# Layer-norm tail of the last row tile: where its third column part lives in PSUM, and the hand-offs among VectorE, ScalarE and GpSimd around it

A Trainium2 kernel in raw Bass, reviewed for correctness before it was run.

## The reference

~~~python
import numpy as np
import jax
import jax.numpy as jnp
def _softmax(x, axis=-1):
    return jax.nn.softmax(x, axis=axis)
def _gelu(x):
    return jax.nn.gelu(x, approximate=True)
def _silu(x):
    return jax.nn.silu(x)
def _sigmoid(x):
    return jax.nn.sigmoid(x)
def _layernorm(x, axis=-1, eps=1e-05):
    m = jnp.mean(x, axis=axis, keepdims=True)
    v = jnp.var(x, axis=axis, keepdims=True)
    return (x - m) / jnp.sqrt(v + eps)
def _scatter_add(tgt, idx, src, axis=0):
    return tgt.at[idx].add(src)
def _segment_sum(src, seg, n):
    return jax.ops.segment_sum(src, seg, n)
kernel_name = 'mk_cond_seq_d1_seqx_r2_b93546'
def setup_inputs(seed: int=0):
    np.random.seed(seed)
    _w = jnp.asarray
    def _rec_inputs():
        import jax
        import jax.numpy as jnp
        _rk = jax.random.key(seed)
        x = -1.528e-05 + 0.9999 * jax.random.normal(jax.random.fold_in(_rk, 1), (8, 512, 1024), jnp.float32)
        _lenS = 512 - jax.random.randint(jax.random.fold_in(_rk, 7), (8,), 0, max(1, 512 // 4) + 1, jnp.int32)
        _lenS2 = 512 - jax.random.randint(jax.random.fold_in(_rk, 8), (8,), 0, max(1, 512 // 4) + 1, jnp.int32)
        itok_B_1_2 = jax.random.randint(jax.random.fold_in(_rk, 11), (8,), 1, 3, jnp.int32)
        return (x, itok_B_1_2)
    x, itok_B_1_2 = _rec_inputs()
    def _L0_cond_setup():
        import jax, jax.numpy as jnp
        import numpy as np
        H = 1024
        K = 512
        R = 3
        B = 8
        S = 1024
        LN_EPS = 1e-05
        key = jax.random.key(seed)
        ks = jax.random.split(key, 8)
        sd_d = 1.0 / np.sqrt(H)
        sd_u = 1.0 / np.sqrt(K)
        return {'role': jax.random.randint(ks[0], (B,), 0, R), 'hidden_states': jax.random.normal(ks[1], (B, S, H), dtype=jnp.float32), 'W_down': jax.random.uniform(ks[2], (R, H, K), jnp.float32, -sd_d, sd_d), 'b_down': jax.random.uniform(ks[3], (R, K), jnp.float32, -sd_d, sd_d), 'W_up': jax.random.uniform(ks[4], (R, K, H), jnp.float32, -sd_u, sd_u), 'b_up': jax.random.uniform(ks[5], (R, H), jnp.float32, -sd_u, sd_u), 'gamma': jnp.ones((R, H), jnp.float32), 'beta': jnp.zeros((R, H), jnp.float32)}
    _L0_cond_all = _L0_cond_setup()
    _L0_cond_in = {k: v for k, v in _L0_cond_all.items() if k in ('W_down', 'b_down', 'W_up', 'b_up', 'gamma', 'beta')}
    del _L0_cond_all
    return {'x': x, 'itok_B_1_2': itok_B_1_2, 'L0_cond_W_down': _L0_cond_in['W_down'], 'L0_cond_b_down': _L0_cond_in['b_down'], 'L0_cond_W_up': _L0_cond_in['W_up'], 'L0_cond_b_up': _L0_cond_in['b_up'], 'L0_cond_gamma': _L0_cond_in['gamma'], 'L0_cond_beta': _L0_cond_in['beta']}
def reference(x, itok_B_1_2, L0_cond_W_down, L0_cond_b_down, L0_cond_W_up, L0_cond_b_up, L0_cond_gamma, L0_cond_beta):
    import jax
    import jax.numpy as jnp
    def _L0_cond_ref(role, hidden_states, W_down, b_down, W_up, b_up, gamma, beta):
        import jax, jax.numpy as jnp
        import numpy as np
        H = 1024
        K = 512
        R = 3
        B = 8
        S = 1024
        LN_EPS = 1e-05
        h = jnp.einsum('bsh,bhk->bsk', hidden_states, W_down[role]) + b_down[role][:, None, :]
        h = jax.nn.gelu(h, approximate=False)
        u = jnp.einsum('bsk,bkh->bsh', h, W_up[role]) + b_up[role][:, None, :]
        y = hidden_states + u
        mean = jnp.mean(y, axis=-1, keepdims=True)
        var = jnp.mean(jnp.square(y - mean), axis=-1, keepdims=True)
        yn = (y - mean) * jax.lax.rsqrt(var + LN_EPS)
        return yn * gamma[role][:, None, :] + beta[role][:, None, :]
    x = _L0_cond_ref(itok_B_1_2, x, L0_cond_W_down, L0_cond_b_down, L0_cond_W_up, L0_cond_b_up, L0_cond_gamma, L0_cond_beta)
    return x
_drawn_inputs = setup_inputs
def setup_inputs(seed=0):
    import zlib
    import numpy as np
    out = dict(_drawn_inputs(seed))
    spreads = {'L0_cond_gamma': (1.0, 0.2), 'L0_cond_beta': (0.0, 0.1)}
    factors = {'L0_cond_b_down': 8.0}
    for name, (base, spread) in spreads.items():
        noise = np.random.default_rng([zlib.crc32(name.encode()), seed]).standard_normal(out[name].shape)
        drawn = base * np.exp(spread * noise) if base else spread * noise
        out[name] = jnp.asarray(drawn.astype(out[name].dtype))
    for name, factor in factors.items():
        out[name] = (out[name] * factor).astype(out[name].dtype)
    return out
~~~

## The kernel before

This version failed with a data race:

~~~text
PsumBankConflict: PSUM bank conflict (core 0): Activation READ(up_ps) and the earlier DVE WRITE(up_ps) both use PSUM bank 7, partitions 0-31, and nothing orders them: the earlier instruction is DVE instruction #261 and engine Activation is only synchronized with DVE instructions through #260. Two engines may not access one 2048-byte PSUM bank within the same 32-partition quadrant at the same time, reads included and whether or not their bytes overlap (here partitions 0-127 on DVE and 0-127 on Activation): the bank is one single-ported RAM per partition and the hardware does not arbitrate. On trn2 the NEFF runs to completion and NRT reports TRAINIUM_NC_ERROR_TYPE_PSUM_COLLISION (NRT_EXEC_COMPLETED_WITH_ERR, code 1004), a colliding read can return corrupted data and a colliding Activation or DVE write is mostly dropped; measured for every pairing of a PE write, an Activation read or write and a DVE read or write in one block, clean across quadrants and across banks. Order the two with a semaphore wait, or put them on different banks. (neuron-cc's scheduler fences such pairs, in a pass concourse does not run; Tile serializes the accesses to each PSUM bank.)
[cut]
~~~

~~~python
from contextlib import ExitStack
import concourse.bass as bass
from concourse import mybir
P = 128
LN_EPS = 1e-05
ALU = mybir.AluOpType
ACT = mybir.ActivationFunctionType
F32 = mybir.dt.float32
BF16 = mybir.dt.bfloat16
F32R = mybir.dt.float32r
I32 = mybir.dt.int32
def bass_role_adapter_layernorm(
    nc: bass.Bass,
    x: bass.AP,
    xT: bass.AP,
    roles: bass.AP,
    W_down: bass.AP,
    b_down_cols: bass.AP,
    W_up: bass.AP,
    b_up: bass.AP,
    gamma: bass.AP,
    beta: bass.AP,
    out: bass.AP,
):
    B, S, H = x.shape
    R, _, K = W_down.shape
    HC = H // P
    KC = K // P
    NT = S // P
    NLOAD = 4
    CPL = HC // NLOAD
    BANK = 512
    HALVES = H // BANK
    WARM_UP = 11
    EARLY = 2 * P
    assert KC == NLOAD and S == BANK and K == BANK and HALVES == 2 and NT == 4 and CPL == 2
    with ExitStack() as ctx:
        def sb(name, shape, dt):
            return ctx.enter_context(nc.sbuf_tensor(name, shape, dt))
        def sem(name):
            return ctx.enter_context(nc.semaphore(name))
        x_stage = sb("x_stage", [P, NLOAD, CPL * S], F32)
        wd_stage = sb("wd_stage", [P, NLOAD, CPL * K], F32)
        wu_stage = sb("wu_stage", [P, KC, H], F32)
        x_hi = sb("x_hi", [P, NLOAD, CPL * S], F32R)
        x_lo = sb("x_lo", [P, NLOAD, CPL * S], F32R)
        wd_hi = sb("wd_hi", [P, NLOAD, CPL * K], F32R)
        wd_lo = sb("wd_lo", [P, NLOAD, CPL * K], F32R)
        wu_hi = sb("wu_hi", [P, KC, H], F32R)
        wu_lo = sb("wu_lo", [P, KC, H], F32R)
        h_full = sb("h_full", [P, KC, S], F32)
        h_hi = sb("h_hi", [P, KC, S], F32R)
        h_lo = sb("h_lo", [P, KC, S], F32R)
        rows = sb("rows", [P, NT, H], F32)
        b_up_row = sb("b_up_row", [P, H], F32)
        gamma_row = sb("gamma_row", [P, H], F32)
        beta_row = sb("beta_row", [P, H], F32)
        b_down_all = sb("b_down_all", [P, R * KC], F32)
        roles_sb = sb("roles_sb", [1, B], I32)
        row_sum = sb("row_sum", [P, NT], F32)
        neg_mean = sb("neg_mean", [P, NT], F32)
        neg_mean_scaled = sb("neg_mean_scaled", [P, NT], F32)
        part_sums = sb("part_sums", [P, 3], F32)
        first_mean = sb("first_mean", [P, 2], F32)
        neg_shift = sb("neg_shift", [P, 1], F32)
        first_var_eps = sb("first_var_eps", [P, 1], F32)
        two_var_eps = sb("two_var_eps", [P, 1], F32)
        square_shift = sb("square_shift", [P, 1], F32)
        known_var = sb("known_var", [P, 1], F32)
        squares = sb("squares", [P, H], BF16)
        var = sb("var", [P, NT], F32)
        part_var = sb("part_var", [P, 3], F32)
        var_eps = sb("var_eps", [P, NT], F32)
        rstd = sb("rstd", [P, NT], F32)
        eps = sb("eps", [P, 1], F32)
        unused = sb("unused", [P, 1], F32)
        minus_half = sb("minus_half", [P, 1], F32)
        down_ps = ctx.enter_context(nc.psum_tensor("down_ps", [P, KC, BANK], F32))
        up_ps = ctx.enter_context(nc.psum_tensor("up_ps", [P, 2, H], F32))
        roles_landed = sem("roles_landed")
        b_down_landed = sem("b_down_landed")
        b_up_landed = sem("b_up_landed")
        gamma_landed = sem("gamma_landed")
        beta_landed = sem("beta_landed")
        x_landed = [sem(f"x_landed{i}") for i in range(NLOAD)]
        wd_landed = [sem(f"wd_landed{i}") for i in range(NLOAD)]
        first_x_landed = [sem(f"first_x_landed{i}") for i in range(NLOAD // 2)]
        first_wd_landed = [sem(f"first_wd_landed{i}") for i in range(NLOAD // 2)]
        early_wd_landed = sem("early_wd_landed")
        wu_landed = [sem(f"wu_landed{i}") for i in range(KC)]
        rows_landed = [sem(f"rows_landed{t}") for t in range(NT)]
        stored = [sem(f"stored{t}") for t in range(NT)]
        last_stored = sem("last_stored")
        x_hi_ready = sem("x_hi_ready")
        wd_hi_ready = sem("wd_hi_ready")
        first_x_hi = sem("first_x_hi")
        first_x_lo = sem("first_x_lo")
        early_wd_hi = sem("early_wd_hi")
        early_wd_lo = sem("early_wd_lo")
        first_wd_hi = sem("first_wd_hi")
        first_wd_lo = sem("first_wd_lo")
        wu_hi_ready = sem("wu_hi_ready")
        h_full_ready = sem("h_full_ready")
        h_hi_ready = sem("h_hi_ready")
        x_split = sem("x_split")
        wd_split = sem("wd_split")
        wu_split = sem("wu_split")
        h_split = sem("h_split")
        d_part_used = sem("d_part_used")
        down_ready = sem("down_ready")
        up_ready = sem("up_ready")
        last_part_ready = sem("last_part_ready")
        biased = sem("biased")
        summed = sem("summed")
        last_part_summed = sem("last_part_summed")
        first_mean_ready = sem("first_mean_ready")
        shift_ready = sem("shift_ready")
        recentred = sem("recentred")
        act_scaled = sem("act_scaled")
        pool_normed = sem("pool_normed")
        square_shift_ready = sem("square_shift_ready")
        known_var_ready = sem("known_var_ready")
        scaled_mean_ready = sem("scaled_mean_ready")
        mean_ready = sem("mean_ready")
        var_ready = sem("var_ready")
        part_var_ready = sem("part_var_ready")
        first_var_eps_ready = sem("first_var_eps_ready")
        two_var_eps_ready = sem("two_var_eps_ready")
        constants_ready = sem("constants_ready")
        var_eps_ready = sem("var_eps_ready")
        rstd_ready = sem("rstd_ready")
        scaled = sem("scaled")
        normed = sem("normed")
        def x_src(batch):
            return xT[batch].rearrange("(n p c) s -> p n (c s)", n=NLOAD, c=CPL)
        def load_role(eng, batch):
            return eng.value_load(roles_sb[0:1, bass.ds(batch, 1)], min_val=0, max_val=R - 1)
        last_tile = up_ps[:, (NT - 1) % 2, :]
        FIRST_HALF, SECOND_HALF = slice(0, BANK), slice(BANK, H)
        PIECES = (FIRST_HALF, slice(BANK, BANK + BANK // 2))
        POOL_PIECE = slice(BANK + BANK // 2, H)
        LAST_PARTS = (FIRST_HALF, PIECES[1], POOL_PIECE)
        LAST_BANKS = (last_tile[:, FIRST_HALF], last_tile[:, PIECES[1]], down_ps[:, 0, 0:BANK // 2])
        centred = h_full[:, :, :].rearrange("p (t i) s -> p t (i s)", t=2)
        def is_first(batch):
            return isinstance(batch, int) and batch == 0
        def is_last(batch):
            return isinstance(batch, int) and batch == B - 1
        block = ctx.enter_context(nc.Block())
        @block.sync
        def _(sp):
            def wd_src(role):
                return W_down[role].rearrange("(n p c) k -> p n (c k)", n=NLOAD, c=CPL)
            def load_x_part(batch, i):
                sp.dma_start(x_stage[:, i, :], x_src(batch)[:, i, :]).then_inc(x_landed[i], 16)
            def load_wd_part(role, i):
                sp.dma_start(wd_stage[:, i, :], wd_src(role)[:, i, :]).then_inc(wd_landed[i], 16)
            def load_ahead(batch, role, i):
                sp.wait_ge(x_split, NLOAD * (batch - 1) + i + 1)
                load_x_part(batch, i)
                sp.wait_ge(wd_split, NLOAD * (batch - 1) + i + 1)
                load_wd_part(role, i)
            def load_wu_part(role, i):
                sp.dma_start(wu_stage[:, i, :], W_up[role, i * P:(i + 1) * P, :]).then_inc(wu_landed[i], 16)
            def load_rows(b, t):
                if not is_first(b):
                    sp.wait_ge(stored[t], 16 * b)
                sp.dma_start(rows[:, t, :], x[b, t * P:(t + 1) * P, :]).then_inc(rows_landed[t], 16)
            def load_role_row(row, param, role, landed):
                sp.dma_start(row[:, :], param[bass.ds(role, 1), :].partition_broadcast(P)).then_inc(landed, 16)
            def store_last(t):
                b = B - 1
                sp.wait_ge(normed, NT * b + t + 1)
                sp.dma_start(out[b, t * P:(t + 1) * P, :], rows[:, t, :]).then_inc(stored[t], 16)
            def load_first_rows(b):
                load_rows(b, 0)
                load_rows(b, 1)
            def steps(b):
                first, last = is_first(b), is_last(b)
                role = load_role(sp, b)
                if not first:
                    load_rows(b, 2)
                    sp.wait_ge(normed, NT * b)
                load_role_row(gamma_row, gamma, role, gamma_landed)
                load_role_row(beta_row, beta, role, beta_landed)
                if first:
                    load_rows(b, 2)
                load_rows(b, 3)
                if last:
                    return
                next_role = load_role(sp, b + 1)
                if first:
                    for i in range(1, NLOAD):
                        load_ahead(1, next_role, i)
                for i in range(KC):
                    sp.wait_ge(wu_split, KC * b + i + 1)
                    load_wu_part(next_role, i)
                sp.wait_ge(biased, NT * (b + 1))
                load_role_row(b_up_row, b_up, next_role, b_up_landed)
                if isinstance(b, int) and b + 2 == B:
                    load_first_rows(b + 1)
                    return
                role_after = load_role(sp, b + 2)
                load_ahead(b + 2, role_after, 0)
                load_ahead(b + 2, role_after, 1)
                load_first_rows(b + 1)
                load_ahead(b + 2, role_after, 2)
                load_ahead(b + 2, role_after, 3)
            def load_first_x(i, c, landed):
                chunk = slice(c * S, (c + 1) * S)
                sp.dma_start(x_stage[:, i, chunk], x_src(0)[:, i, chunk]).then_inc(landed, 16)
            def load_first_wd(i, cols, landed):
                sp.dma_start(wd_stage[:, i, cols], wd_src(first_role)[:, i, cols]).then_inc(landed, 16)
            sp.dma_start(roles_sb[:, :], roles).then_inc(roles_landed, 16)
            sp.wait_ge(roles_landed, 16)
            first_role = nc.s_assert_within(sp.value_load(roles_sb[0:1, 0:1]), min_val=0, max_val=R - 1,
                                            skip_runtime_bounds_check_because="the value is checked on ScalarE")
            load_first_wd(0, slice(0, EARLY), early_wd_landed)
            load_first_wd(0, slice(EARLY, K), first_wd_landed[0])
            load_first_wd(0, slice(K, CPL * K), wd_landed[0])
            load_first_x(1, 0, first_x_landed[1])
            load_first_wd(1, slice(0, K), first_wd_landed[1])
            load_first_x(1, 1, x_landed[1])
            load_first_wd(1, slice(K, CPL * K), wd_landed[1])
            for i in range(2, NLOAD):
                load_x_part(0, i)
                load_wd_part(first_role, i)
            for i in range(KC):
                load_wu_part(first_role, i)
            load_ahead(1, load_role(sp, 1), 0)
            load_role_row(b_up_row, b_up, first_role, b_up_landed)
            load_first_rows(0)
            steps(0)
            with sp.Fori(1, B - 2) as b:
                steps(b)
            steps(B - 2)
            steps(B - 1)
            for t in range(NT - 1):
                store_last(t)
            for i, piece in enumerate(PIECES):
                sp.wait_ge(normed, NT * B + i)
                sp.dma_start(out[B - 1, (NT - 1) * P:NT * P, piece], rows[:, NT - 1, piece]).then_inc(last_stored, 16)
            for t in range(NT - 1):
                sp.wait_ge(stored[t], 16 * B)
            sp.wait_ge(stored[NT - 1], 16 * (B - 1))
            sp.wait_ge(last_stored, 16 * (len(PIECES) + 1))
        @block.tensor
        def _(pe):
            PASSES = ((wd_hi, x_hi), (wd_hi, x_lo), (wd_lo, x_hi))
            def down(n, c, kc, down_pass, start=False, stop=False):
                wd_part, x_part = PASSES[down_pass]
                return pe.matmul(down_ps[:, kc, :], wd_part[:, n, c * K + kc * P:c * K + (kc + 1) * P],
                                 x_part[:, n, c * S:(c + 1) * S], start=start, stop=stop)
            def up(t, kc):
                for h_part, wu_part in ((h_hi, wu_hi), (h_hi, wu_lo), (h_lo, wu_hi)):
                    for i in range(HALVES):
                        half = slice(i * BANK, (i + 1) * BANK)
                        mm = pe.matmul(up_ps[:, t % 2, half], h_part[:, kc, t * P:(t + 1) * P], wu_part[:, kc, half],
                                       start=(kc == 0 and h_part is h_hi and wu_part is wu_hi),
                                       stop=(kc == KC - 1 and h_part is h_lo))
                return mm
            def up_last(kc, part, bank):
                for h_part, wu_part in ((h_hi, wu_hi), (h_hi, wu_lo), (h_lo, wu_hi)):
                    mm = pe.matmul(bank, h_part[:, kc, (NT - 1) * P:NT * P], wu_part[:, kc, part],
                                   start=(kc == 0 and h_part is h_hi and wu_part is wu_hi),
                                   stop=(kc == KC - 1 and h_part is h_lo))
                return mm
            def first_chunk():
                pe.wait_ge(first_x_hi, 1)
                for kc in range(EARLY // P):
                    pe.wait_ge(early_wd_hi, kc + 1)
                    down(0, 0, kc, 0, start=True)
                    pe.wait_ge(first_x_lo, 1)
                    down(0, 0, kc, 1)
                pe.wait_ge(early_wd_lo, 1)
                for kc in range(EARLY // P):
                    down(0, 0, kc, 2)
                for down_pass in range(len(PASSES)):
                    if down_pass == 0:
                        pe.wait_ge(first_wd_hi, 1)
                    elif down_pass == 2:
                        pe.wait_ge(first_wd_lo, 1)
                    for kc in range(EARLY // P, KC):
                        down(0, 0, kc, down_pass, start=(down_pass == 0))
            def chunk(n, c):
                for down_pass in range(len(PASSES)):
                    if down_pass == 0:
                        pe.wait_ge(x_hi_ready if c else first_x_hi, n + 1)
                        pe.wait_ge(wd_hi_ready if c else first_wd_hi, n + 1)
                    elif down_pass == 1:
                        pe.wait_ge(x_split if c else first_x_lo, n + 1)
                    else:
                        pe.wait_ge(wd_split if c else first_wd_lo, n + 1)
                    for kc in range(KC):
                        mm = down(n, c, kc, down_pass)
                return mm
            def steps(b):
                first = is_first(b)
                if not first:
                    pe.wait_ge(h_split, KC * b)
                for n in range(NLOAD // 2):
                    parts = NLOAD * b + n + 1
                    if first:
                        if n == 0:
                            first_chunk()
                        else:
                            chunk(n, 0)
                        mm = chunk(n, 1)
                        mm.then_inc(d_part_used, 1)
                        continue
                    for down_pass in range(len(PASSES)):
                        if down_pass == 0:
                            pe.wait_ge(x_hi_ready, parts)
                            pe.wait_ge(wd_hi_ready, parts)
                        elif down_pass == 1:
                            pe.wait_ge(x_split, parts)
                        elif down_pass == 2:
                            pe.wait_ge(wd_split, parts)
                        for c in range(CPL):
                            for kc in range(KC):
                                mm = down(n, c, kc, down_pass, start=(n == 0 and down_pass == 0 and c == 0))
                    mm.then_inc(d_part_used, 1)
                if first:
                    pe.wait_ge(x_split, NLOAD - 1)
                    pe.wait_ge(wd_split, NLOAD - 1)
                    for kc in range(KC):
                        for c in range(CPL):
                            for down_pass in range(len(PASSES)):
                                down(NLOAD - 2, c, kc, down_pass)
                for kc in range(KC):
                    for n in range(NLOAD - 1 if first else NLOAD // 2, NLOAD):
                        if kc == 0:
                            pe.wait_ge(x_split, NLOAD * b + n + 1)
                            pe.wait_ge(wd_split, NLOAD * b + n + 1)
                        for c in range(CPL):
                            for down_pass in range(len(PASSES)):
                                mm = down(n, c, kc, down_pass,
                                          stop=(n == NLOAD - 1 and c == CPL - 1 and down_pass == len(PASSES) - 1))
                    mm.then_inc(down_ready, 1)
                for t in range(NT):
                    if t < 2:
                        if not first:
                            pe.wait_ge(summed, NT * b - 2 + t + 1)
                    else:
                        pe.wait_ge(summed, NT * b + t - 1)
                    if is_last(b) and t == NT - 1:
                        for part, bank in zip(LAST_PARTS, LAST_BANKS):
                            for kc in range(KC):
                                mm = up_last(kc, part, bank)
                            mm.then_inc(last_part_ready, 1)
                        continue
                    for kc in range(KC):
                        if t == 0:
                            pe.wait_ge(wu_split, KC * b + kc + 1)
                            pe.wait_ge(h_split, KC * b + kc + 1)
                        mm = up(t, kc)
                    mm.then_inc(up_ready, 1)
            for _ in range(WARM_UP):
                pe.matmul(up_ps[:, 0, 0:BANK], nc.const_aps.tensor(1.0, [P, P], BF16),
                          nc.const_aps.tensor(1.0, [P, BANK], BF16), start=True, stop=True)
            steps(0)
            with pe.Fori(1, B - 1) as b:
                steps(b)
            steps(B - 1)
        @block.scalar
        def _(act):
            def round_x_part(batch, i):
                act.wait_ge(x_landed[i], 16 * (batch + 1))
                act.copy(x_hi[:, i, :], x_stage[:, i, :]).then_inc(x_hi_ready, 1)
            def round_wd_part(batch, i):
                act.wait_ge(wd_landed[i], 16 * (batch + 1))
                act.copy(wd_hi[:, i, :], wd_stage[:, i, :]).then_inc(wd_hi_ready, 1)
            def round_first(hi, stage, i, chunk, landed, ready):
                act.wait_ge(landed, 16)
                act.copy(hi[:, i, chunk], stage[:, i, chunk]).then_inc(ready, 1)
            def round_next_x(b, i):
                if i < NLOAD // 2:
                    act.wait_ge(d_part_used, (NLOAD // 2) * b + i + 1)
                else:
                    act.wait_ge(down_ready, KC * (b + 1))
                round_x_part(b + 1, i)
            def round_next_part(b, i):
                round_next_x(b, i)
                round_wd_part(b + 1, i)
            def round_wu(b, i):
                act.wait_ge(wu_landed[i], 16 * (b + 1))
                act.copy(wu_hi[:, i, :], wu_stage[:, i, :]).then_inc(wu_hi_ready, 1)
            def store(b, t):
                act.wait_ge(normed, NT * b + t + 1)
                act.dma_start(out[b, t * P:(t + 1) * P, :], rows[:, t, :]).then_inc(stored[t], 16)
            def gelu(b, kc, role):
                act.wait_ge(down_ready, KC * b + kc + 1)
                if not is_first(b):
                    act.wait_ge(normed, NT * b)
                bias = b_down_all[:, bass.ds(role * KC + kc, 1)]
                act.activation(h_full[:, kc, :], down_ps[:, kc, :], ACT.Gelu, bias=bias).then_inc(h_full_ready, 1)
                act.wait_ge(h_full_ready, KC * b + kc + 1)
                act.copy(h_hi[:, kc, :], h_full[:, kc, :]).then_inc(h_hi_ready, 1)
            def variance(b, t):
                tiles = NT * b + t + 1
                act.wait_ge(summed, tiles)
                act.mul(neg_mean_scaled[:, t:t + 1], row_sum[:, t:t + 1], -1.0 / H * H ** -0.5).then_inc(scaled_mean_ready, 1)
                act.mul(neg_mean[:, t:t + 1], row_sum[:, t:t + 1], -1.0 / H).then_inc(mean_ready, 1)
                act.wait_ge(scaled_mean_ready, tiles)
                act.activation(squares[:, :], rows[:, t, :], ACT.Square, bias=neg_mean_scaled[:, t:t + 1],
                               scale=H ** -0.5, accum_out=var[:, t:t + 1]).then_inc(var_ready, 1)
            def last_variance():
                act.wait_ge(last_part_summed, 1)
                act.mul(first_mean[:, 0:1], part_sums[:, 0:1], -1.0 / BANK * H ** -0.5).then_inc(first_mean_ready, 1)
                act.mul(first_mean[:, 1:2], part_sums[:, 0:1], -1.0 / BANK).then_inc(first_mean_ready, 1)
                act.wait_ge(first_mean_ready, 1)
                act.activation(squares[:, 0:BANK], last_tile[:, 0:BANK], ACT.Square, bias=first_mean[:, 0:1],
                               scale=H ** -0.5, accum_out=part_var[:, 0:1]).then_inc(part_var_ready, 1)
                act.wait_ge(first_mean_ready, 2)
                act.activation(last_tile[:, FIRST_HALF], last_tile[:, FIRST_HALF], ACT.Identity,
                               bias=first_mean[:, 1:2]).then_inc(recentred, 1)
                for i in (1, 2):
                    part = LAST_PARTS[i]
                    act.wait_ge(last_part_summed, i + 1)
                    act.activation(squares[:, part], last_tile[:, part], ACT.Square,
                                   scale=H ** -0.5, accum_out=part_var[:, i:i + 1]).then_inc(part_var_ready, 1)
            def scale_last_columns():
                t = NT - 1
                act.wait_ge(scaled, NT * B + 1)
                act.wait_ge(rstd_ready, NT * B)
                act.mul(centred[:, t % 2, POOL_PIECE], last_tile[:, POOL_PIECE], rstd[:, t:t + 1]).then_inc(act_scaled, 1)
            def store_last_columns():
                t = NT - 1
                act.wait_ge(pool_normed, 1)
                act.dma_start(out[B - 1, t * P:NT * P, POOL_PIECE], rows[:, t, POOL_PIECE]).then_inc(last_stored, 16)
            def first_steps():
                role = load_role(act, 0)
                for i in range(KC):
                    round_wu(0, i)
                round_next_x(0, 0)
                gelu(0, 0, role)
                round_wd_part(1, 0)
                for kc in range(1, KC):
                    gelu(0, kc, role)
                round_next_part(0, 1)
                variance(0, 0)
                round_next_part(0, 2)
                variance(0, 1)
                store(0, 0)
                round_next_part(0, 3)
                variance(0, 2)
                store(0, 1)
            def steps(b):
                last = is_last(b)
                role = load_role(act, b)
                act.wait_ge(up_ready, NT * b)
                round_wu(b, 0)
                variance(b - 1, NT - 1)
                store(b - 1, NT - 2)
                for i in range(1, KC):
                    round_wu(b, i)
                store(b - 1, NT - 1)
                if not last:
                    round_next_part(b, 0)
                    round_next_x(b, 1)
                gelu(b, 0, role)
                if not last:
                    round_wd_part(b + 1, 1)
                gelu(b, 1, role)
                gelu(b, 2, role)
                gelu(b, 3, role)
                if not last:
                    round_next_part(b, 2)
                    round_next_part(b, 3)
                variance(b, 0)
                variance(b, 1)
                if not last:
                    store(b, 0)
                variance(b, 2)
                if not last:
                    store(b, 1)
            act.dma_start(x_stage[:, 0, 0:S], x_src(0)[:, 0, 0:S]).then_inc(first_x_landed[0], 16)
            act.dma_start(x_stage[:, 0, S:CPL * S], x_src(0)[:, 0, S:CPL * S]).then_inc(x_landed[0], 16)
            act.wait_ge(constants_ready, 2)
            act.activation(unused[:, :], eps[:, :], ACT.Gelu)
            round_first(x_hi, x_stage, 0, slice(0, S), first_x_landed[0], first_x_hi)
            round_first(wd_hi, wd_stage, 0, slice(0, P), early_wd_landed, early_wd_hi)
            round_first(wd_hi, wd_stage, 0, slice(P, EARLY), early_wd_landed, early_wd_hi)
            round_first(wd_hi, wd_stage, 0, slice(EARLY, K), first_wd_landed[0], first_wd_hi)
            round_first(x_hi, x_stage, 0, slice(S, CPL * S), x_landed[0], x_hi_ready)
            round_first(wd_hi, wd_stage, 0, slice(K, CPL * K), wd_landed[0], wd_hi_ready)
            round_first(x_hi, x_stage, 1, slice(0, S), first_x_landed[1], first_x_hi)
            round_first(wd_hi, wd_stage, 1, slice(0, K), first_wd_landed[1], first_wd_hi)
            round_first(x_hi, x_stage, 1, slice(S, CPL * S), x_landed[1], x_hi_ready)
            round_first(wd_hi, wd_stage, 1, slice(K, CPL * K), wd_landed[1], wd_hi_ready)
            act.dma_start(b_down_all[:, :], b_down_cols).then_inc(b_down_landed, 16)
            for i in range(2, NLOAD):
                round_x_part(0, i)
                round_wd_part(0, i)
            act.wait_ge(roles_landed, 16)
            act.wait_ge(b_down_landed, 16)
            first_steps()
            with act.Fori(1, B - 1) as b:
                steps(b)
            steps(B - 1)
            last_variance()
            scale_last_columns()
            store_last_columns()
        @block.gpsimd
        def _(pool):
            def inverse_deviation(b, t):
                pool.wait_ge(var_ready, NT * b + t + 1)
                pool.tensor_tensor(var_eps[:, t:t + 1], var[:, t:t + 1], eps[:, :], ALU.add).then_inc(var_eps_ready, 1)
                pool.wait_ge(var_eps_ready, NT * b + t + 1)
                pool.tensor_tensor(rstd[:, t:t + 1], var_eps[:, t:t + 1], minus_half[:, :],
                                   ALU.pow).then_inc(rstd_ready, 1)
            def last_inverse_deviation():
                t = NT - 1
                pool.wait_ge(part_var_ready, 1)
                pool.tensor_tensor(first_var_eps[:, :], part_var[:, 0:1], eps[:, :], ALU.add).then_inc(first_var_eps_ready, 1)
                pool.wait_ge(first_var_eps_ready, 1)
                pool.wait_ge(part_var_ready, 2)
                pool.tensor_tensor(two_var_eps[:, :], part_var[:, 1:2], first_var_eps[:, :], ALU.add).then_inc(two_var_eps_ready, 1)
                pool.wait_ge(shift_ready, 1)
                pool.tensor_tensor(square_shift[:, :], neg_shift[:, :], neg_shift[:, :], ALU.mult).then_inc(square_shift_ready, 1)
                pool.wait_ge(square_shift_ready, 1)
                pool.wait_ge(two_var_eps_ready, 1)
                pool.tensor_tensor(known_var[:, :], two_var_eps[:, :], square_shift[:, :],
                                   ALU.subtract).then_inc(known_var_ready, 1)
                pool.wait_ge(known_var_ready, 1)
                pool.wait_ge(part_var_ready, 3)
                pool.tensor_tensor(var_eps[:, t:t + 1], part_var[:, 2:3], known_var[:, :], ALU.add).then_inc(var_eps_ready, 1)
                pool.wait_ge(var_eps_ready, NT * B)
                pool.tensor_tensor(rstd[:, t:t + 1], var_eps[:, t:t + 1], minus_half[:, :],
                                   ALU.pow).then_inc(rstd_ready, 1)
            def finish_last_columns():
                t = NT - 1
                pool.wait_ge(beta_landed, 16 * B)
                pool.wait_ge(act_scaled, 1)
                pool.tensor_tensor(rows[:, t, POOL_PIECE], centred[:, t % 2, POOL_PIECE], beta_row[:, POOL_PIECE],
                                   ALU.add).then_inc(pool_normed, 1)
            pool.memset(eps[:, :], LN_EPS).then_inc(constants_ready, 1)
            pool.memset(minus_half[:, :], -0.5).then_inc(constants_ready, 1)
            pool.wait_ge(constants_ready, 2)
            with pool.Fori(0, B - 1) as b:
                for t in range(NT):
                    inverse_deviation(b, t)
            for t in range(NT - 1):
                inverse_deviation(B - 1, t)
            last_inverse_deviation()
            finish_last_columns()
        @block.vector
        def _(dve):
            def split_x_part(batch, i):
                dve.wait_ge(x_hi_ready, NLOAD * batch + i + 1)
                dve.tensor_tensor(x_lo[:, i, :], x_stage[:, i, :], x_hi[:, i, :].bitcast(F32),
                                  ALU.subtract).then_inc(x_split, 1)
            def split_wd_part(batch, i):
                dve.wait_ge(wd_hi_ready, NLOAD * batch + i + 1)
                dve.tensor_tensor(wd_lo[:, i, :], wd_stage[:, i, :], wd_hi[:, i, :].bitcast(F32),
                                  ALU.subtract).then_inc(wd_split, 1)
            def split_first(lo, stage, hi, i, chunk, hi_ready, ready):
                dve.wait_ge(hi_ready, i + 1)
                dve.tensor_tensor(lo[:, i, chunk], stage[:, i, chunk], hi[:, i, chunk].bitcast(F32),
                                  ALU.subtract).then_inc(ready, 1)
            def split_first_part():
                split_first(x_lo, x_stage, x_hi, 0, slice(0, S), first_x_hi, first_x_lo)
                dve.wait_ge(early_wd_hi, 2)
                split_first(wd_lo, wd_stage, wd_hi, 0, slice(0, EARLY), early_wd_hi, early_wd_lo)
                split_first(wd_lo, wd_stage, wd_hi, 0, slice(EARLY, K), first_wd_hi, first_wd_lo)
                split_first(x_lo, x_stage, x_hi, 0, slice(S, CPL * S), x_hi_ready, x_split)
                split_first(wd_lo, wd_stage, wd_hi, 0, slice(K, CPL * K), wd_hi_ready, wd_split)
            def split_wu(b, i):
                dve.wait_ge(wu_hi_ready, KC * b + i + 1)
                dve.tensor_tensor(wu_lo[:, i, :], wu_stage[:, i, :], wu_hi[:, i, :].bitcast(F32),
                                  ALU.subtract).then_inc(wu_split, 1)
            def split_h(b, kc):
                dve.wait_ge(h_hi_ready, KC * b + kc + 1)
                dve.tensor_tensor(h_lo[:, kc, :], h_full[:, kc, :], h_hi[:, kc, :].bitcast(F32),
                                  ALU.subtract).then_inc(h_split, 1)
            def bias_tile(b, t):
                if t == 0:
                    dve.wait_ge(b_up_landed, 16 * (b + 1))
                dve.wait_ge(rows_landed[t], 16 * (b + 1))
                dve.tensor_tensor(rows[:, t, :], rows[:, t, :], b_up_row[:, :], ALU.add).then_inc(biased, 1)
            def sum_tile(b, t):
                dve.wait_ge(biased, NT * b + t + 1)
                dve.wait_ge(up_ready, NT * b + t + 1)
                dve.scalar_tensor_tensor(out=rows[:, t, :], in0=up_ps[:, t % 2, :], scalar=1.0,
                                         in1=rows[:, t, :], op0=ALU.mult, op1=ALU.add,
                                         accum_out=row_sum[:, t:t + 1]).then_inc(summed, 1)
            def sum_first_half():
                t, half = NT - 1, slice(0, BANK)
                dve.wait_ge(biased, NT * B)
                dve.wait_ge(last_part_ready, 1)
                dve.scalar_tensor_tensor(out=last_tile[:, half], in0=last_tile[:, half], scalar=1.0,
                                         in1=rows[:, t, half], op0=ALU.mult, op1=ALU.add,
                                         accum_out=part_sums[:, 0:1]).then_inc(last_part_summed, 1)
            def sum_part(i):
                t, part = NT - 1, LAST_PARTS[i]
                dve.wait_ge(first_mean_ready, 2)
                dve.wait_ge(last_part_ready, i + 1)
                dve.scalar_tensor_tensor(out=last_tile[:, part], in0=LAST_BANKS[i], scalar=first_mean[:, 1:2],
                                         in1=rows[:, t, part], op0=ALU.add, op1=ALU.add,
                                         accum_out=part_sums[:, i:i + 1]).then_inc(last_part_summed, 1)
            def last_norm():
                t = NT - 1
                dve.wait_ge(last_part_summed, 3)
                dve.tensor_scalar(neg_shift[:, :], part_sums[:, 2:3], part_sums[:, 1:2], -1.0 / H,
                                  ALU.add, ALU.mult).then_inc(shift_ready, 1)
                dve.wait_ge(shift_ready, 1)
                dve.wait_ge(recentred, 1)
                for i, half in enumerate((FIRST_HALF, SECOND_HALF)):
                    dve.wait_ge(part_var_ready, 3 if i else 1)
                    dve.scalar_tensor_tensor(out=last_tile[:, half], in0=last_tile[:, half], scalar=neg_shift[:, :],
                                             in1=gamma_row[:, half], op0=ALU.add, op1=ALU.mult).then_inc(scaled, 1)
                dve.wait_ge(rstd_ready, NT * B)
                for i, piece in enumerate(PIECES):
                    dve.wait_ge(scaled, NT * B + i)
                    if i == 1:
                        dve.wait_ge(act_scaled, 1)
                    dve.scalar_tensor_tensor(out=rows[:, t, piece], in0=last_tile[:, piece],
                                             scalar=rstd[:, t:t + 1], in1=beta_row[:, piece],
                                             op0=ALU.mult, op1=ALU.add).then_inc(normed, 1)
            def centre_tile(b, t):
                if t == 0:
                    dve.wait_ge(gamma_landed, 16 * (b + 1))
                dve.wait_ge(mean_ready, NT * b + t + 1)
                dve.scalar_tensor_tensor(out=centred[:, t % 2, :], in0=rows[:, t, :], scalar=neg_mean[:, t:t + 1],
                                         in1=gamma_row[:, :], op0=ALU.add, op1=ALU.mult).then_inc(scaled, 1)
            def finish_tile(b, t):
                if t == 0:
                    dve.wait_ge(beta_landed, 16 * (b + 1))
                dve.wait_ge(var_ready, NT * b + t + 1)
                dve.wait_ge(rstd_ready, NT * b + t + 1)
                dve.wait_ge(scaled, NT * b + t + 1)
                dve.scalar_tensor_tensor(out=rows[:, t, :], in0=centred[:, t % 2, :], scalar=rstd[:, t:t + 1],
                                         in1=beta_row[:, :], op0=ALU.mult, op1=ALU.add).then_inc(normed, 1)
            def first_steps():
                for i in range(KC):
                    split_wu(0, i)
                split_x_part(1, 0)
                split_h(0, 0)
                split_wd_part(1, 0)
                for kc in range(1, KC):
                    split_h(0, kc)
                bias_tile(0, 0)
                bias_tile(0, 1)
                sum_tile(0, 0)
                up_steps(0)
            def down_steps(b):
                sum_tile(b - 1, NT - 1)
                split_wu(b, 0)
                centre_tile(b - 1, NT - 1)
                split_x_part(b, 3)
                split_wd_part(b, 3)
                split_wu(b, 1)
                finish_tile(b - 1, NT - 1)
                split_wu(b, 2)
                split_wu(b, 3)
                for kc in range(KC):
                    split_h(b, kc)
                bias_tile(b, 0)
                bias_tile(b, 1)
            def up_steps(b):
                bias_tile(b, 2)
                centre_tile(b, 0)
                split_x_part(b + 1, 1)
                finish_tile(b, 0)
                split_wd_part(b + 1, 1)
                sum_tile(b, 1)
                bias_tile(b, 3)
                centre_tile(b, 1)
                finish_tile(b, 1)
                sum_tile(b, 2)
                split_x_part(b + 1, 2)
                centre_tile(b, 2)
                split_wd_part(b + 1, 2)
                finish_tile(b, 2)
            def steps(b):
                down_steps(b)
                split_x_part(b + 1, 0)
                split_wd_part(b + 1, 0)
                sum_tile(b, 0)
                up_steps(b)
            def last_steps():
                b = B - 1
                down_steps(b)
                bias_tile(b, 2)
                bias_tile(b, 3)
                for t in range(NT - 2):
                    sum_tile(b, t)
                    centre_tile(b, t)
                    finish_tile(b, t)
                sum_tile(b, NT - 2)
                centre_tile(b, NT - 2)
                sum_first_half()
                finish_tile(b, NT - 2)
                sum_part(1)
                sum_part(2)
                last_norm()
            split_first_part()
            split_first(x_lo, x_stage, x_hi, 1, slice(0, S), first_x_hi, first_x_lo)
            split_first(wd_lo, wd_stage, wd_hi, 1, slice(0, K), first_wd_hi, first_wd_lo)
            split_first(x_lo, x_stage, x_hi, 1, slice(S, CPL * S), x_hi_ready, x_split)
            split_first(wd_lo, wd_stage, wd_hi, 1, slice(K, CPL * K), wd_hi_ready, wd_split)
            for i in range(2, NLOAD):
                split_x_part(0, i)
                split_wd_part(0, i)
            first_steps()
            with dve.Fori(1, B - 1) as b:
                steps(b)
            last_steps()
def kernel(**inputs):
    import numpy as np
    import concourse.bacc as bacc
    from concourse.bass_utils import run_bass_kernel_spmd
    x = np.ascontiguousarray(inputs["x"])
    roles = np.ascontiguousarray(inputs["itok_B_1_2"])
    b_down = np.ascontiguousarray(inputs["L0_cond_b_down"])
    R, K = b_down.shape
    arrays = {
        "x": x,
        "xT": np.ascontiguousarray(x.transpose(0, 2, 1)),
        "roles": roles.reshape(1, -1),
        "W_down": np.ascontiguousarray(inputs["L0_cond_W_down"]),
        "b_down_cols": np.ascontiguousarray(b_down.reshape(R, K // P, P).transpose(2, 0, 1).reshape(P, -1)),
        "W_up": np.ascontiguousarray(inputs["L0_cond_W_up"]),
        "b_up": np.ascontiguousarray(inputs["L0_cond_b_up"]),
        "gamma": np.ascontiguousarray(inputs["L0_cond_gamma"]),
        "beta": np.ascontiguousarray(inputs["L0_cond_beta"]),
    }
    nc = bacc.Bacc("TRN2", target_bir_lowering=False, num_devices=1)
    args = [nc.dram_tensor(name, a.shape, mybir.dt.from_np(a.dtype), kind="ExternalInput").ap()
            for name, a in arrays.items()]
    out = nc.dram_tensor("out", x.shape, mybir.dt.from_np(x.dtype), kind="ExternalOutput").ap()
    bass_role_adapter_layernorm(nc, *args, out)
    result = run_bass_kernel_spmd(nc, [arrays], core_ids=[0])
    return result.results[0]["out"]
~~~

## The change

The last row tile of the last batch is finished in three column parts, so that summing, squaring and scaling overlap across engines. This version keeps each part in the PSUM bank its matmuls wrote: the first half and the next quarter in the two banks of `last_tile`, the last quarter in `down_ps[:, 0, 0:BANK // 2]`. Sum, square, gamma scaling and final scaling all address `LAST_BANKS[i]`, so VectorE and ScalarE can work on different parts at once without sharing a bank. The gamma step becomes three instructions, and the wait that kept VectorE's final step behind ScalarE's scaling is dropped.

~~~diff
--- before.py
+++ after.py
@@ -135,9 +135,9 @@
             return xT[batch].rearrange("(n p c) s -> p n (c s)", n=NLOAD, c=CPL)
         def load_role(eng, batch):
             return eng.value_load(roles_sb[0:1, bass.ds(batch, 1)], min_val=0, max_val=R - 1)
         last_tile = up_ps[:, (NT - 1) % 2, :]
-        FIRST_HALF, SECOND_HALF = slice(0, BANK), slice(BANK, H)
+        FIRST_HALF = slice(0, BANK)
         PIECES = (FIRST_HALF, slice(BANK, BANK + BANK // 2))
         POOL_PIECE = slice(BANK + BANK // 2, H)
         LAST_PARTS = (FIRST_HALF, PIECES[1], POOL_PIECE)
         LAST_BANKS = (last_tile[:, FIRST_HALF], last_tile[:, PIECES[1]], down_ps[:, 0, 0:BANK // 2])
@@ -416,15 +416,15 @@
                                bias=first_mean[:, 1:2]).then_inc(recentred, 1)
                 for i in (1, 2):
                     part = LAST_PARTS[i]
                     act.wait_ge(last_part_summed, i + 1)
-                    act.activation(squares[:, part], last_tile[:, part], ACT.Square,
+                    act.activation(squares[:, part], LAST_BANKS[i], ACT.Square,
                                    scale=H ** -0.5, accum_out=part_var[:, i:i + 1]).then_inc(part_var_ready, 1)
             def scale_last_columns():
                 t = NT - 1
-                act.wait_ge(scaled, NT * B + 1)
+                act.wait_ge(scaled, NT * B + 2)
                 act.wait_ge(rstd_ready, NT * B)
-                act.mul(centred[:, t % 2, POOL_PIECE], last_tile[:, POOL_PIECE], rstd[:, t:t + 1]).then_inc(act_scaled, 1)
+                act.mul(centred[:, t % 2, POOL_PIECE], LAST_BANKS[2], rstd[:, t:t + 1]).then_inc(act_scaled, 1)
             def store_last_columns():
                 t = NT - 1
                 act.wait_ge(pool_normed, 1)
                 act.dma_start(out[B - 1, t * P:NT * P, POOL_PIECE], rows[:, t, POOL_PIECE]).then_inc(last_stored, 16)
@@ -594,9 +594,9 @@
             def sum_part(i):
                 t, part = NT - 1, LAST_PARTS[i]
                 dve.wait_ge(first_mean_ready, 2)
                 dve.wait_ge(last_part_ready, i + 1)
-                dve.scalar_tensor_tensor(out=last_tile[:, part], in0=LAST_BANKS[i], scalar=first_mean[:, 1:2],
+                dve.scalar_tensor_tensor(out=LAST_BANKS[i], in0=LAST_BANKS[i], scalar=first_mean[:, 1:2],
                                          in1=rows[:, t, part], op0=ALU.add, op1=ALU.add,
                                          accum_out=part_sums[:, i:i + 1]).then_inc(last_part_summed, 1)
             def last_norm():
                 t = NT - 1
@@ -604,18 +604,16 @@
                 dve.tensor_scalar(neg_shift[:, :], part_sums[:, 2:3], part_sums[:, 1:2], -1.0 / H,
                                   ALU.add, ALU.mult).then_inc(shift_ready, 1)
                 dve.wait_ge(shift_ready, 1)
                 dve.wait_ge(recentred, 1)
-                for i, half in enumerate((FIRST_HALF, SECOND_HALF)):
-                    dve.wait_ge(part_var_ready, 3 if i else 1)
-                    dve.scalar_tensor_tensor(out=last_tile[:, half], in0=last_tile[:, half], scalar=neg_shift[:, :],
-                                             in1=gamma_row[:, half], op0=ALU.add, op1=ALU.mult).then_inc(scaled, 1)
+                for i, part in enumerate(LAST_PARTS):
+                    dve.wait_ge(part_var_ready, i + 1)
+                    dve.scalar_tensor_tensor(out=LAST_BANKS[i], in0=LAST_BANKS[i], scalar=neg_shift[:, :],
+                                             in1=gamma_row[:, part], op0=ALU.add, op1=ALU.mult).then_inc(scaled, 1)
                 dve.wait_ge(rstd_ready, NT * B)
                 for i, piece in enumerate(PIECES):
                     dve.wait_ge(scaled, NT * B + i)
-                    if i == 1:
-                        dve.wait_ge(act_scaled, 1)
-                    dve.scalar_tensor_tensor(out=rows[:, t, piece], in0=last_tile[:, piece],
+                    dve.scalar_tensor_tensor(out=rows[:, t, piece], in0=LAST_BANKS[i],
                                              scalar=rstd[:, t:t + 1], in1=beta_row[:, piece],
                                              op0=ALU.mult, op1=ALU.add).then_inc(normed, 1)
             def centre_tile(b, t):
                 if t == 0:
~~~

## The check

The check is the build for the chip, then a run in the instruction-level simulator with its race detector on. The run must end, and the outputs must be finite and agree with the reference within bounds. The ways it can end:

A. it passes
B. a data race: two accesses to the same memory (SBUF, PSUM or DRAM) that nothing orders, a PSUM bank conflict among them
C. a semaphore race: a wait that different increments can meet, or an increment or clear that is not ordered with a wait and can change what the wait sees
D. deadlock or hang: instructions wait on each other for ever, whether the build finds the cycle, the simulator stops, or the run times out
E. NaN or inf turns up in an output or on the way
F. wrong values: finite, but they differ from the reference by more than the check allows
G. a read of memory that was never written or still holds another tile's data, or an access out of bounds
H. the build refuses the kernel: no space, an operand or instruction that the hardware rules do not allow, or a check of the builder such as low-precision accumulation
I. the chip stops the program with an error

## The review, before the run

**Banks.** `down_ps` fills banks 0-3 and `up_ps` banks 4-7, which agrees with the tool's "bank 7". `last_tile = up_ps[:, 1, :]` is banks 6 and 7. The parts therefore sit in bank 6 (512 columns), bank 7 (256) and bank 0 (256). The old conflict was ScalarE squaring part 1 in bank 7 while `sum_part(2)` wrote part 2 into the same bank. The Trainium skill's PSUM page says collisions go by bank and quadrant, so each bank's chain needs its own order.

**Bank 6.**
- PE to `sum_first_half`: `last_part_ready` 1.
- To ScalarE Square and the in-place Identity: `last_part_summed` 1.
- To VectorE's gamma step: `dve.wait_ge(recentred, 1)`.
- To the final read: `scaled` 32.

**Bank 7.**
- PE to `sum_part(1)`: `last_part_ready` 2.
- To Square: `last_part_summed` 2.
- To the gamma step: `part_var_ready` 2.
- To the final read: `scaled` 33.
- Nothing else enters this bank in between. Columns 768:1024 of `last_tile` hold stale sums that nobody reads.

**Bank 0.**
- The last `gelu(7, 0)` read precedes `h_split`, which PE waits for at `t == 0`, so PE may overwrite.
- PE to `sum_part(2)`: `last_part_ready` 3.
- To Square: `last_part_summed` 3.
- To the gamma step: `part_var_ready` 3.
- To ScalarE's `mul`: `act.wait_ge(scaled, NT * B + 2)`.

**Counting `scaled`.** `centre_tile` runs for every tile but the last, giving 31. The three gamma steps make 32, 33 and 34. ScalarE waits for 34, the increment for part 2. VectorE's final pieces wait for 32 and 33, which match parts 0 and 1. All increments come from VectorE in program order.

**The dropped `act_scaled` wait.** It separated ScalarE's read of bank 7 from VectorE's final read of bank 7. ScalarE now reads bank 0 while VectorE reads banks 6 and 7. GpSimd still waits for `act_scaled` before it reads `centred`.

**`centred` (aliases `h_full`).** ScalarE writes `centred[:, 1, POOL_PIECE]` after `scaled` 34. VectorE's last read of that half, `finish_tile(7, 1)`, is far earlier in its program order. Safe.

**`rows`.** GpSimd writes `POOL_PIECE` after `act_scaled`, which follows `scaled` 34 and so follows `sum_part(2)`'s read. VectorE writes the other two pieces, which are disjoint. The stores wait for `normed` 32 and 33 (31 from `finish_tile` plus one per piece) and for `pool_normed` 1. `last_stored` ends at 48 and the only wait on it is for 48.

**Same-engine reads after writes.** `neg_shift` is covered by `shift_ready`, `part_sums` by `last_part_summed` 3, and `first_mean` by 1 and 2. The GpSimd chain waits after every link.

**Deadlock.** ScalarE issues both means before it waits for part 1. `sum_part(1)` needs only those and PE. GpSimd needs `part_var_ready` 3 and `shift_ready`. Neither depends on the last tile's `rstd`, so there is no cycle. PE's last tile needs `summed` 30, which comes from `sum_tile(7, 1)`.

**Accumulation flags.** Each part has its own bank and starts with `kc == 0`, `h_hi`, `wu_hi`, so no group clears another's bits.

**Shapes and names.** `gamma_row[:, part]`, `squares[:, part]` and `LAST_BANKS[i]` are 512, 256 and 256 wide. `SECOND_HALF` has no remaining use. Each `scalar_tensor_tensor` has one PSUM tensor input, and all PSUM accesses here are fp32.

**Numerics.** Parts 1 and 2 are stored less the first-half mean, and Identity subtracts the same mean from part 0. The variance is the sum of squares over H less the squared shift, computed in the right order on GpSimd. The algebra is unchanged by the edit, and cancellation is mild for data near unit scale.

**Least trust.** The stretch after `sum_part(2)`, through `last_norm`, `scale_last_columns` and GpSimd's finish. The earlier run stopped at ScalarE's square of part 1, so that run gives little assurance about later hand-offs. The counts above close every one found.

Chances: A 92%, B 3%, C 1%, D 1%, E 0.5%, F 1.5%, G 0.3%, H 0.5%, I 0.2%.
Forecast: A.

## The result

The version passed the check.

## Why

**What the earlier run decides.** It reported "Activation READ(up_ps) and the earlier DVE WRITE(up_ps) both use PSUM bank 7", with ScalarE synchronized one VectorE instruction short. The code before has one pair that fits. ScalarE's Square of part 1 waits for `last_part_summed` 2, while `sum_part(2)` comes next on VectorE and wrote its result into the same bank. The columns were disjoint, but the message says that does not matter.

**Why that pair is gone.** `out=LAST_BANKS[i]` keeps part 2 in `down_ps`, bank 0. The two instructions may still overlap, now on banks 7 and 0. No wait was added here; the separation of banks does the work.

**Two waits that became weaker.** The gamma step on part 1 now waits for `part_var_ready` 2, where the second half used to wait for 3. ScalarE may still be squaring part 2, but in bank 0. VectorE's final step no longer waits for `act_scaled`; it reads banks 6 and 7 while ScalarE's `mul` reads `LAST_BANKS[2]` in bank 0. Had that `mul` kept `last_tile[:, POOL_PIECE]`, the two reads would meet unordered in bank 7, and the scaled values would come from tile 1's stale matmul sums (not run).

**One wait that had to grow.** `centre_tile` leaves `scaled` at 31. The three gamma steps raise it to 32, 33 and 34, and part 2 is the third. `act.wait_ge(scaled, NT * B + 2)` waits for 34. The old 33 would have let ScalarE read bank 0 while VectorE was still multiplying part 2 by gamma (not run). VectorE's final pieces wait for 32 and 33, which belong to parts 0 and 1.

**Reuse of bank 0.** `gelu(7, 0)` reads it before `h_full_ready`; `h_hi_ready` and `h_split` follow from that. PE waits for `h_split` at `t == 0`, long before its third part goes to `down_ps[:, 0, 0:BANK // 2]`. `sum_part(2)` then waits for `last_part_ready` 3, and Square for `last_part_summed` 3.

**Numbers.** All readers moved with the writer: Square and gamma step reach part 2 as `LAST_BANKS[i]`, `mul` as `LAST_BANKS[2]`. A Square left on `last_tile[:, part]` for part 2 would have taken tile 1's old sums into the variance, and could also have met the part 1 gamma step in bank 7 (not run). `gamma_row[:, part]` keeps 512, 256 and 256 columns beside their banks. The variance is unchanged in form, with the shift of all three parts taken out once.

**What stays open.** The pass shows that the whole version holds in the simulator on the inputs checked. No run leaves out one changed line, so the need for each is argued from the code. The earlier tool text is cut after its first message, so whether that version had other faults is not shown.

## On a chip

The PSUM page of the Trainium skill says the chip does not arbitrate bank collisions, so on a chip freedom from collisions rests on the bank placement and semaphore waits in the code, in which the simulator's detector reported no race. Whether the chip's own Gelu and power results stay within the bounds, and how long the tail takes, is shown by nothing above.

## The review in hindsight

The forecast was right. The deciding step was to lay out the banks, "banks 6 and 7", 512 and 256 columns, with the third part in bank 0, and then follow each bank from PE to its last reader. That showed that the old conflict was gone, and that the two weakened waits were covered by separate banks.

Counting `scaled` closed the place most open to an off-by-one: 31 from `centre_tile`, then 32, 33, 34, with ScalarE waiting for the last. The review also asked what the dropped `act_scaled` wait had protected, and found that GpSimd still has its own wait for it.

Its caution about the earlier run was fair, since a report of one conflict says nothing about the hand-offs after it. No real flaw shows; the 8% left for other outcomes fits a tail with so many semaphores.

## What to carry to other kernels

When a PSUM conflict is cured by moving data to another bank, check that every later reader and writer of those columns moved too, and follow each bank from its first write to its last read. When one instruction on a shared counter is split into several, recount the counter and match each wait with the increment of the part it needs. Before dropping a wait because the two accesses it kept apart now use different banks, check what else it ordered: a value handed over, the reuse of a buffer, later instructions of the waiting engine, and any other engine that relies on the same semaphore.
